# A change to a kernel

A Trainium2 kernel in raw Bass. Each change is traced through the code before it is run; then its result is given, and at the end why.

## The inputs

From the reference program:

~~~python
kernel_name = 'mk_seq_preln_d1_jaxref_r8_daf3a8'
~~~

The reference program's inputs, by name, type and shape:

~~~text
L0_attn_x: float32 [1, 2048, 256]
L0_attn_global_tokens: float32 [1, 16, 256]
L0_attn_ln_scale: float32 [256]
L0_attn_ln_bias: float32 [256]
L0_attn_Wq: float32 [256, 256]
L0_attn_Wk: float32 [256, 256]
L0_attn_Wv: float32 [256, 256]
L0_attn_Wo: float32 [256, 256]
L0_ffn_gate_w: float32 [64, 256]
L0_ffn_w_gate: float32 [64, 176, 256]
L0_ffn_w_up: float32 [64, 176, 256]
L0_ffn_w_down: float32 [64, 256, 176]
L0_ffn_sh_gate: float32 [352, 256]
L0_ffn_sh_up: float32 [352, 256]
L0_ffn_sh_down: float32 [256, 352]
~~~

## The kernel

This version passes the check below. Parts that the changes do not touch are left out, as marked.

~~~python
from contextlib import ExitStack
import concourse.bass as bass
from concourse import mybir
F32 = mybir.dt.float32
BF16 = mybir.dt.bfloat16
I32 = mybir.dt.int32
U32 = mybir.dt.uint32
ALU = mybir.AluOpType
ACT = mybir.ActivationFunctionType
AX = mybir.AxisListType
P = 128
T, D = 2048, 256
NT = T // P
DC = D // P
H, HD, G, WIN = 16, 16, 16, 32
BLK = 64
NB = P // BLK
WK = WIN + BLK
NK = WK + G
RG = 4
NJ = H // RG
HV = HD + 1
EX, TOPK, F, FS = 64, 6, 176, 352
CAP = 2 * ((T * TOPK + EX - 1) // EX)
MAIN = 256
TPE = CAP // P
FT = F - P
W1C = 2 * P + 64 + FT
META = D
ROW = 272
ZW = 2176
ZN = EX * P * ROW // (P * ZW)
LN_EPS = 1e-5
SM_SCALE = float(HD) ** -0.5
NEG = -1e30
BIG = 1 << 15
UN = 4
FC = 3
NL = 6
NTL = 2
# ... lines 41 to 46 stand in the diff
    def __init__(self, off, i=None, coef=0):
        self.off, self.i, self.coef = off, i, coef
    def __add__(self, n):
        return Step(self.off + n, self.i, self.coef)
    def __sub__(self, n):
# ... lines 52 to 59 left out
    def slot(self):
# ... lines 61 to 64 left out
    def first(self, n=1):
        return self.i is None and self.off < n
def build(nc, x, glob, ln_s, ln_b, wq, wk, wv, wo, gate, w1, w2, shg, shu, shd, out):
    rows = nc.dram_tensor("expert_rows", (EX * CAP, ROW), F32, kind="Internal").ap()
    acc_a = nc.dram_tensor("acc_a", (T + CAP, D), F32, kind="Internal").ap()
    acc_b = nc.dram_tensor("acc_b", (T + CAP, D), F32, kind="Internal").ap()
    with ExitStack() as ctx:
        def sb(name, shape, dt=F32):
            return ctx.enter_context(nc.sbuf_tensor(name, shape, dt))
        def sem(name):
            return ctx.enter_context(nc.semaphore(name))
        def sem2(name, n=2):
            return [sem(f"{name}{j}") for j in range(n)]
        PS = ctx.enter_context(nc.psum_tensor("PS", [P, 8, 512], F32))
# ... lines 79 to 83 left out
        ident = sb("ident", [P, P])
        tri = sb("tri", [P, P], BF16)
        ones = sb("ones", [P, P], BF16)
        mask = sb("mask", [P, NB, NK])
        parity = sb("parity", [P, 2])
        iota_e = sb("iota_e", [P, EX])
# ... lines 90 to 93 left out
        wq_s, wk_s, wv_s, wo_s = (sb(n, [P, DC, D]) for n in ("wq_s", "wk_s", "wv_s", "wo_s"))
        gate_s = sb("gate_s", [P, DC, EX])
# ... lines 96 to 107 left out
        res_scale = sb("res_scale", [P, NT])
        res_shift = sb("res_shift", [P, NT])
        stats3 = sb("stats3", [P, 6])
        mv3 = sb("mv3", [P, 2])
        rstd3 = sb("rstd3", [P, 1])
        veps = sb("veps", [P, 1])
# ... lines 114 to 118 left out
        VW = sb("VW", [P, UN, NB, H, HV])
        SMX = sb("SMX", [P, NT * D])
        SM = SMX[:, 0:2 * H * NK].rearrange("p (t h k) -> p t h k", t=2, h=H)
        XA = SMX[:, :].rearrange("p (t d) -> p t d", t=NT)
        smax = sb("smax", [P, 2, H])
        PT = sb("PT", [P, RG, NJ, P])
        rden = sb("rden", [P, H])
        AO = sb("AO", [P, 2, D])
        AOT = sb("AOT", [P, 2, DC, P])
        X1 = sb("X1", [P, NT, D])
        XR = sb("XR", [P, UN, ROW])
        X2T = sb("X2T", [P, NT, DC, P])
        gmax = sb("gmax", [P, 1])
        gexp = sb("gexp", [P, EX])
        gsum = sb("gsum", [P, 1])
        etop = sb("etop", [P, TOPK])
        esum = sb("esum", [P, 1])
        wsum = sb("wsum", [P, 1])
        winv = sb("winv", [P, 1])
        top = sb("top", [P, 8])
        topi = sb("topi", [P, 8], U32)
        hot = sb("hot", [P, 2, TOPK, EX], BF16)
        half = sb("half", [P, TOPK // 2, EX], BF16)
        hotp = sb("hotp", [P, TOPK, EX])
        M = sb("M", [P, 2, EX], BF16)
        Macc = sb("Macc", [P, EX], BF16)
        place = sb("place", [P, TOPK])
        over = sb("over", [P, TOPK])
        slotf = sb("slotf", [P, TOPK])
        slot = sb("slot", [P, UN, TOPK], I32)
# ... lines 149 to 153 left out
        TH2 = sb("TH2", [P, FC, 2 * P])
        SG2 = sb("SG2", [P, FC, 2 * P])
        SH2 = sb("SH2", [P, FC, 2 * P])
        W1 = sb("W1", [P, UN, DC, W1C])
        W2 = sb("W2", [P, UN, 2, D])
        XG = sb("XG", [P, UN, 2, ROW])
# ... lines 160 to 168 left out
        XB = sb("XB", [P, NT, D])
# ... lines 170 to 172 left out
        ident_ready, mask_ready = sem("ident_ready"), sem("mask_ready")
# ... lines 174 to 180 left out
        norm_ready = sem("norm_ready")
        stat1, var1_ready, xn_ready = sem("stat1"), sem("var1_ready"), sem("xn_ready")
        xt_done, xt_evac = sem("xt_done"), sem("xt_evac")
        aot_done, aot_evac = sem("aot_done"), sem("aot_evac")
        qk_done, qk_evac = sem("qk_done"), sem("qk_evac")
        vo_done, v_evac, x1_ready = sem("vo_done"), sem("v_evac"), sem("x1_ready")
        vw_loaded = sem2("vw_loaded", UN)
        s_done, s_read = sem("s_done"), sem("s_read")
        max_ready, exp_ready = sem("max_ready"), sem("exp_ready")
        pt_done, pt_evac, pv_done = sem("pt_done"), sem("pt_evac"), sem("pv_done")
# ... lines 191 to 197 stand in the diff
        pos_read = sem("pos_read")
        token_ready = sem("token_ready")
        slot_ready, slot_stored = sem("slot_ready"), sem2("slot_stored", UN)
        cnt_done, cmax_ready = sem("cnt_done"), sem("cmax_ready")
# ... lines 202 to 204 left out
        g2_done, u2_done, d2_done = sem("g2_done"), sem("u2_done"), sem("d2_done")
        th2_ready, sg2_ready, sh2_ready = sem("th2_ready"), sem("sg2_ready"), sem("sh2_ready")
        sh_mul, shd_done, sh_add = sem("sh_mul"), sem("shd_done"), sem("sh_add")
# ... lines 208 to 221 left out
        S_ps = PS[:, 0:4, 0:NJ * NK].rearrange("p g (j k) -> p g j k", j=NJ)
        SM_v = SM[:, :, :, :].rearrange("p t (g j) k -> p t g j k", g=RG)
        PT_ps = PS[0:NK, 0:4, :].rearrange("p g (j q) -> p g j q", j=NJ)
        AOT_ps = PS[:, 4, 0:D].rearrange("p (c q) -> p c q", c=DC)
        XT_ps = PS[:, 4, D:2 * D].rearrange("p (c q) -> p c q", c=DC)
        O_ps = PS[:, 4, 0:H * HV].rearrange("p (h v) -> p h v", h=H)
        X2T_ps = PS[:, 5, 0:D].rearrange("p (c q) -> p c q", c=DC)
        gate_ps = PS[:, 5, D:D + EX]
        pos_ps = PS[:, 5, D + EX:D + 2 * EX]
        cnt_ps = PS[:, 5, D + 2 * EX:D + 3 * EX]
        down_ps = PS[:, 6, 0:D]
        V_ps = PS[:, 6, 0:D]
        WO_ps = PS[:, 6, D:2 * D]
        u_ps = PS[:, 6, 0:FSP].rearrange("p (f t) -> p f t", f=FC)
        Q_ps = PS[:, 7, 0:D].rearrange("p (c q) -> p c q", c=DC)
        K_ps = PS[:, 7, D:2 * D].rearrange("p (c q) -> p c q", c=DC)
        g_ps = PS[:, 7, 0:FSP].rearrange("p (f t) -> p f t", f=FC)
        LB, LP, LC, LD, LE, LF = 1, 2, 3, 4, 5, 6
        def steps(step):
            for j in range(max(LP + NT + NPAIR + 1, NT + LF)):
                step(j)
        def live(b):
            return 0 <= b < NT
        def early(b):
            return 0 <= b < NL
        def pair_halves():
            yield 0, slice(0, 2)
            yield 1, slice(2, FC)
        def pair_ps(first, h):
            n = (2 - h) * 2 * P
            return PS[:, first + h, 0:n].rearrange("p (f t) -> p f t", t=2 * P)
        def vw_all(b):
            return 48 * (b // UN + 1) - (16 if b % UN == 0 else 0)
# ... lines 255 to 265 left out
        NE = 3
# ... lines 267 to 272 left out
        def _(sp):
# ... lines 274 to 289 left out
            def weights(e, j):
                sp.dma_start(W1[:, j], w1[bass.ds(e, 1)].rearrange("e p c n -> p (e c) n")).then_inc(ew_loaded[j], 16)
                sp.dma_start(W2[:, j, 0, :], w2[bass.ds(e, 1), 0:P].rearrange("e p n -> p (e n)")).then_inc(ew_loaded[j], 16)
                sp.dma_start(W2[0:FT, j, 1, :], w2[bass.ds(e, 1), P:F].rearrange("e p n -> p (e n)")).then_inc(ew_loaded[j], 16)
            slots = rows.rearrange("(e t p) r -> e p t r", t=TPE, p=P)
# ... lines 295 to 341 left out
            def held(v, q):
                return v[:, q * NQ:(q + 1) * NQ, :]
# ... lines 344 to 348 left out
                sp.dma_start(held(XB, q), quarter(acc_b, q)).then_inc(b_in[q], 16)
            for q in range(4):
                sp.wait_ge(sum_ready, q + 1)
                sp.dma_start(tokens(out, q), held(X1, q)).then_inc(out_stored, 16)
# ... lines 353 to 358 stand in the diff
                    pe.matmul(PS[:, 0, c * G:(c + 1) * G], wk_s[:, d, c * P:(c + 1) * P], gT[:, d, :],
                              start=(d == 0), stop=(d == DC - 1))
            for d in range(DC):
                mm = pe.matmul(PS[WK:NK, 1, 0:D], gT[:, d, :], wv_s[:, d, :], start=(d == 0), stop=(d == DC - 1),
                               tile_position=(0, WK))
            mm.then_inc(glob_done, 1)
            def step(s):
                a, b1, b2, c, d1, d2, e1, e2 = (s - k for k in (0, LB, LP, LC, LD, LE, LE, LF))
                if live(b1):
# ... lines 368 to 370 left out
                    else:
                        pe.wait_ge(s_read, RG * b1)
                    if b1 > 1:
                        pe.wait_ge(pt_evac, RG * (b1 - 1))
# ... lines 375 to 383 left out
                if live(d1):
                    pe.wait_ge(x2_ready, d1 + 1)
                    if d1 > 0:
                        pe.wait_ge(gexp_ready, d1)
                        pe.wait_ge(topi_ready, d1)
                    if d1 > 1:
                        pe.wait_ge(pos_read, d1 - 1)
                    for k in range(DC):
                        mm = pe.transpose(X2T_ps[:, k, :], XR[:, d1 % UN, k * P:(k + 1) * P], ident[:, :])
                    mm.then_inc(x2t_done, 1)
                if live(a):
                    pe.wait_ge(xn_ready, a + 1)
                    if c >= 0:
                        pe.wait_ge(ao_ready, c + 1)
                    if a == 0:
                        pe.wait_ge(ident_ready, 1)
                    else:
                        pe.wait_ge(xt_evac, a)
# ... lines 402 to 407 stand in the diff
                        mm = pe.transpose(AOT_ps[:, k, :], AO[:, c % 2, k * P:(k + 1) * P], ident[:, :])
                    mm.then_inc(aot_done, 1)
                if early(e2):
                    pe.wait_ge(sh_mul, e2 + 1)
# ... lines 412 to 425 left out
                def transposes(n):
                    pe.wait_ge(exp_ready, RG * b2 + n + 1)
# ... lines 428 to 437 left out
                if live(a) or live(c):
                    if a > 0:
                        pe.wait_ge(v_evac, min(a, NT))
                    if c > 0:
                        pe.wait_ge(x1_ready, c)
                    if early(e2):
                        pe.wait_ge(sh_add, e2 + 1)
# ... lines 445 to 448 left out
                if live(c):
                    pe.wait_ge(aot_evac, c + 1)
                    if c == 0:
                        pe.wait_ge(wog_loaded, 16 * 2)
                    for k in range(DC):
                        mm = pe.matmul(WO_ps, AOT[:, c % 2, k, :], wo_s[:, k, :], start=(k == 0), stop=(k == DC - 1))
                if live(a) or live(c):
                    mm.then_inc(vo_done, 1)
                if live(d1):
# ... lines 458 to 475 stand in the diff
                if live(a):
                    if a > 0:
                        pe.wait_ge(qk_evac, a)
                    else:
                        pe.wait_ge(wq_loaded, 16)
                    if early(e1):
                        pe.wait_ge(sg_ready, e1 + 1)
                    for ps, w in ((Q_ps, wq_s), (K_ps, wk_s)):
                        for k in range(DC):
                            for m in range(DC):
# ... lines 486 to 491 stand in the diff
                    if early(e2):
                        pe.wait_ge(sh_add, e2 + 1)
                    for f in range(FC):
                        for k in range(DC):
                            mm = pe.matmul(u_ps[:, f, :], shu_s[:, k, f * P:(f + 1) * P], X2T[:, e1, k, :],
                                           start=(k == 0), stop=(k == DC - 1))
                    mm.then_inc(u_done, 1)
                if live(b2):
                    pe.wait_ge(xt_evac, min(a + 1, NT))
                    if live(c):
                        pe.wait_ge(aot_evac, c + 1)
                    pe.wait_ge(vw_loaded[b2 % UN], vw_all(b2))
                    for n in range(RG):
                        pe.wait_ge(pt_evac, RG * b2 + n + 1)
                        for k in range(DC):
                            for e in range(2):
                                h = 8 * k + 2 * n + e
                                for q in range(NB):
                                    mm = pe.matmul(O_ps[q * BLK:(q + 1) * BLK, h, :],
# ... lines 511 to 517 stand in the diff
                else:
                    pe.wait_ge(sg2_ready, 2 * min(p, NPAIR))
                    if p > NPAIR:
                        pe.wait_ge(th2_ready, 2 * p)
                for h, fs in pair_halves():
                    for f in range(fs.start, fs.stop):
                        for k in range(DC):
# ... lines 525 to 533 stand in the diff
                                           X2T[:, b:b + 2, k, :], start=(k == 0), stop=(k == DC - 1))
                    mm.then_inc(u2_done, 1)
            def pair_down(p):
                pe.wait_ge(sh2_ready, 2 * p + 2)
                pe.wait_ge(sh_add, NL + 2 * p)
                for t in range(2):
                    for f in range(FC):
# ... lines 541 to 563 stand in the diff
                    pe.wait_ge(xg_loaded[e.slot], e.turn(16, 16 + base * 16 // UN))
                    if base or not e.first(2):
                        pe.wait_ge(et_evac, e.times(1, base - 1))
                    for t in range(nt):
                        for d in range(DC):
                            mm = pe.transpose(PS[:, e.odd, d * MAIN + t * P:d * MAIN + (t + 1) * P],
                                              XG[:, e.slot, t, d * P:(d + 1) * P], ident[:, :])
# ... lines 571 to 586 left out
                def down(e):
# ... lines 588 to 591 left out
                    for t in range(nt):
                        pe.matmul(PS[:, 5 + q, t * D:(t + 1) * D], HE[:, q, 0, t * P:(t + 1) * P], W2[:, j, 0, :],
                                  start=True, stop=False)
                        mm = pe.matmul(PS[:, 5 + q, t * D:(t + 1) * D], HE[:, q, 1, t * P:(t + 1) * P],
                                       W2[:, j, 1, :], start=False, stop=True)
                    mm.then_inc(dn_done, 1)
                def step(e):
                    if has(e + 1):
                        hidden(e + 1)
                    if has(e + 2):
                        rows_t(e + 2)
# ... lines 603 to 608 stand in the diff
            with pe.If(most > MAIN):
                experts(EX, TPE - MAIN // P)
                pe.wait_ge(cmax_ready, 1)
# ... lines 612 to 618 stand in the diff
        @block.scalar
        def _(act):
            chunk = "(c p) n -> p c n"
            for dst, src in ((gT, glob), (wk_s, wk), (wv_s, wv)):
                act.dma_start(dst[:, :, :], src.rearrange(chunk, p=P)).then_inc(gkv_loaded, 16)
            act.dma_start(wq_s[:, :, :], wq.rearrange(chunk, p=P)).then_inc(wq_loaded, 16)
            act.wait_ge(ident_ready, 1)
            act.activation(etop[:, 0:1], power[:, 0:1], ACT.Exp)
            act.wait_ge(dconst, 2)
            def normalise(a):
                if a in (0, 1, NQ):
                    act.wait_ge(norm_ready, min(a, 2) + 1)
                if a >= 2:
                    act.wait_ge(xt_done, a - 1)
                act.activation(XN[:, a % 2, :], X1[:, a, :], ACT.Identity,
                               bias=shift1[:, a:a + 1], scale=scale1[:, a:a + 1]).then_inc(xn_ready, 1)
# ... lines 635 to 650 left out
            def pt_copies(b, first):
                for n in (first, first + 1):
                    act.wait_ge(pt_done, RG * b + n + 1)
                    if b > 0:
                        act.wait_ge(pv_done, RG * (b - 1) + n + 1)
                    act.copy(PT[0:NK, n], PT_ps[:, n]).then_inc(pt_evac, 1)
            def step(s):
                a, b1, b2, c, d1, d2, e1 = (s - k for k in (0, LB, LP, LC, LD, LE, LE))
# ... lines 659 to 667 left out
                if live(a):
# ... lines 669 to 676 left out
                    for k in range(DC):
                        i = act.activation(xnT[:, a % 2, k, :], XT_ps[:, k, :], ACT.Identity,
                                           bias=lns[:, 1, k:k + 1], scale=lns[:, 0, k:k + 1])
# ... lines 680 to 708 left out
                if live(a):
# ... lines 710 to 720 left out
                    act.copy(KW[:, a % 2, :, 1, 0:WK], K_ps[:, :, BLK - WIN:P]).then_inc(qk_evac, 1)
                if live(d1):
                    act.wait_ge(gmax_ready, d1 + 1)
                    act.wait_ge(topi_ready, d1 + 1)
                    if live(d2):
                        act.wait_ge(pos_read, d2 + 1)
                    if d1 > 0:
                        act.wait_ge(wts_ready, d1)
                    act.activation(etop[:, :], top[:, 0:TOPK], ACT.Exp, bias=gmax[:, 0:1], accum_out=esum[:, 0:1])
                    act.activation(gexp[:, :], gate_ps, ACT.Exp, bias=gmax[:, 0:1],
                                   accum_out=gsum[:, 0:1]).then_inc(gexp_ready, 1)
# ... lines 732 to 749 stand in the diff
                n = nt * P
                def silus(e):
                    q = e.odd
                    act.wait_ge(gu_done, e.times(1, base + 1))
                    if base or not e.first(2):
                        act.wait_ge(h_ready, e.times(2, 2 * base - 2))
                    act.activation(SL[:, q, 0, 0:n], PS[:, 2 + q, 0:n], ACT.Silu).then_inc(silu_ready, 1)
                    act.wait_ge(gt_done, e.times(1, base + 1))
                    act.activation(SL[0:FT, q, 1, 0:n], PS[0:FT, TAIL[q], 0:n], ACT.Silu).then_inc(silu_ready, 1)
                def weighted(e):
                    act.wait_ge(dn_done, e.times(1, base + 1))
                    act.wait_ge(idx_ready, e.times(1, base + 1))
                    if base or not e.first(UN):
                        act.wait_ge(y_stored[e.slot], e.turn(16 * nt, base // UN * 32))
# ... lines 764 to 787 left out
        def _(dve):
# ... lines 789 to 808 left out
            for q, (first, n) in enumerate(PIECES):
# ... lines 810 to 812 left out
                for t in range(first, first + n):
                    dve.wait_ge(stat1, t + 1)
                    dve.bn_aggr(mv1[:, t, :], stats[:, t, :]).then_inc(var1_ready, 1)
# ... lines 816 to 830 left out
            def link(ins):
                linked[0] += 1
                ins.then_inc(dve_l, 1)
                dve.wait_ge(dve_l, linked[0])
# ... lines 835 to 840 stand in the diff
                    if b1 == 0:
                        dve.wait_ge(mask_ready, 1)
                        mk = mask[:, :, :].unsqueeze(1).broadcast_to([P, DC, NB, NK])
                    else:
                        mk = mask[:, 1, :].unsqueeze(1).broadcast_to([P, NJ, NK])
                    for g in range(RG):
                        if g % 2 == 0:
                            dve.wait_ge(s_done, 2 * b1 + g // 2 + 1)
                        if g == 0 and b1 >= 2:
                            dve.wait_ge(pt_done, RG * (b1 - 1))
# ... lines 851 to 853 left out
                        dve.scalar_tensor_tensor(out=sm, in0=sp_, scalar=SM_SCALE,
                                                 in1=mk,
                                                 op0=ALU.mult, op1=ALU.add).then_inc(s_read, 1)
                if early(e2):
                    dve.wait_ge(shd_done, e2 + 1)
                    dve.scalar_tensor_tensor(out=X1[:, e2, :], in0=down_ps, scalar=res_shift[:, e2:e2 + 1], in1=X1[:, e2, :],
                                             op0=ALU.add, op1=ALU.add).then_inc(sh_add, 1)
                if live(b1):
                    for k in range(2):
                        dve.wait_ge(s_read, RG * b1 + 2 * k + 2)
                        if k == 0 and b1 >= 2:
                            dve.wait_ge(exp_ready, RG * (b1 - 1))
                        h = slice(8 * k, 8 * k + 8)
                        dve.tensor_reduce(smax[:, b1 % 2, h], SM[:, b1 % 2, h, :], AX.X, ALU.max, negate=True)\
                           .then_inc(max_ready, 1)
                if early(e1):
                    dve.wait_ge(tanh_ready, e1 + 1)
                    if e1 > 0:
                        dve.wait_ge(sh_mul, e1)
# ... lines 873 to 933 stand in the diff
                    if e1 > 0:
                        dve.wait_ge(shd_done, e1)
# ... lines 936 to 947 stand in the diff
                    b = NL + 2 * p + t
# ... lines 949 to 980 stand in the diff
                n = nt * P
                def choices(e):
                    j = e.slot
                    link = Chain(dve_e, e, NE, base * NE)
                    dve.wait_ge(xg_loaded[j], e.turn(16, 16 + base // UN * 16))
                    if base or not e.first(UN):
                        dve.wait_ge(y_stored[j], e.turn(16 * nt, base // UN * 32))
                    idx, wts = (XG[:, j, 0:nt, META + k * TOPK:META + (k + 1) * TOPK] for k in range(2))
                    token = XG[:, j, 0:nt, META + 2 * TOPK]
# ... lines 990 to 995 left out
                    dve.scalar_tensor_tensor(out=dest[:, j, 0:nt], in0=lost[:, 0:nt], scalar=-1.0, in1=token,
                                             op0=ALU.add, op1=ALU.add).then_inc(idx_ready, 1)
# ... lines 998 to 1032 left out
            def add_a(q):
                x1, xa = (v[:, q * NQ:(q + 1) * NQ, :] for v in (X1, XA))
# ... lines 1035 to 1037 left out
            def add_b(q):
                x1, xb = (v[:, q * NQ:(q + 1) * NQ, :] for v in (X1, XB))
# ... lines 1040 to 1061 left out
        def _(pool):
            count = [0]
            def link(ins):
                count[0] += 1
                ins.then_inc(cst, 1)
                pool.wait_ge(cst, count[0])
# ... lines 1068 to 1111 left out
            def step(s):
                c, d1, d2 = s - LC, s - LD, s - LE
                if live(c):
                    pool.wait_ge(var_ready, c + 1)
                    if c > 0:
                        pool.wait_ge(x2_ready, c)
                    pool.tensor_tensor(rstd3[:, :], veps[:, :], power[:, 0:1], ALU.pow).then_inc(rstd_ready, 1)
                if c * 2 in range(ZN):
                    for k in (2 * c, 2 * c + 1):
                        zero_piece(pool, 2, k).then_inc(tile_zeroed[2], 16)
                if live(d1):
                    if d1 >= UN:
                        pool.wait_ge(slot_stored[d1 % UN], 96 * (d1 // UN))
# ... lines 1125 to 1131 stand in the diff
                    pool.tensor_tensor(Macc[:, :], Macc[:, :], M[:, d2 % 2, :], ALU.add).then_inc(macc_ready, 1)
                    if d2 < TPE:
                        pool.wait_ge(tile_zeroed[d2], 16 * ZN)
                    pool.wait_ge(slot_ready, d2 + 1)
                    pool.wait_ge(wts_ready, d2 + 1)
                    pool.wait_ge(token_ready, d2 + 1)
                    for k in range(TOPK):
                        pool.indirect_dma_start(rows, bass.IndirectOffsetOnAxis(ap=slot[:, d2 % UN, k:k + 1], axis=0),
                                                XR[:, d2 % UN, :], None, bounds_check=EX * CAP - 1,
                                                oob_is_err=False).then_inc(slot_stored[d2 % UN], 16)
            steps(step)
            for t in range(UN):
                pool.wait_ge(slot_stored[t], 96 * NT // UN)
# ... lines 1145 to 1215 left out
~~~

## The check

Each version is built for the chip and then run in the instruction-level simulator with its race detector on. The run must end, and the outputs must be finite and agree with the reference within bounds. A version can fail by a data race, a semaphore race, a deadlock, NaN or inf, wrong values, a read of memory that it has not written, or a refusal by the build. The simulator fills memory that was never written with NaN and refuses most reads of bytes that still belong to an earlier tile. The race detector takes semaphore waits and drains, with what follows from them, as order. Queue order serves between TensorE's matmuls and transposes, except in the row-tile case below; on another engine it does not order a compute instruction's write after an earlier compute instruction's read, whatever the distance. It also counts as data races, when nothing orders them, two engines on one PSUM bank and 32-partition quadrant, reads included; two matmuls from different row tiles of one tiling mode into one bank and quadrant; and two Pool instructions in which different Q7 cores both read or both write the same 16 partitions, the cores being counted from each operand's start partition. A wait on an engine's compute instruction covers its earlier compute instructions. Most reads of SBUF or PSUM bytes last written under another tensor's name are refused, padding included.

## Change 1, to the kernel above

~~~diff
--- before.py
+++ after.py
@@ -41,6 +41,7 @@
 NPAIR = (NT - NL - NTL) // 2
 NTP = NTL // 2
 NQ = NT // 4
+WARM = (10, 3, 5)
 PIECES = ((0, 1), (1, 3), (4, 4), (8, 4), (12, 4))
 FSP = FC * P
 class Step:
@@ -191,7 +192,7 @@
         ao_ready, x2_ready = sem("ao_ready"), sem("x2_ready")
         var_ready, rstd_ready = sem("var_ready"), sem("rstd_ready")
         x2t_done, x2t_evac = sem("x2t_done"), sem("x2t_evac")
-        gp_done = sem("gp_done")
+        gate_done, pos_done = sem("gate_done"), sem("pos_done")
         gmax_ready, gexp_ready, topi_ready = sem("gmax_ready"), sem("gexp_ready"), sem("topi_ready")
         choice_ready, wts_ready = sem("choice_ready"), sem("wts_ready")
         m_ready, macc_ready = sem("m_ready"), sem("macc_ready")
@@ -353,6 +354,11 @@
             sp.wait_ge(out_stored, 16 * 4)
         @block.tensor
         def _(pe):
+            def warm(n):
+                for _ in range(n):
+                    pe.matmul(PS[:, 5, 0:P], ident[:, :], ident[:, :], start=True, stop=True)
+            pe.wait_ge(ident_ready, 1)
+            warm(WARM[0])
             pe.wait_ge(gkv_loaded, 16 * 3)
             for c in range(DC):
                 for d in range(DC):
@@ -402,6 +408,8 @@
                     for k in range(DC):
                         mm = pe.transpose(XT_ps[:, k, :], XN[:, a % 2, k * P:(k + 1) * P], ident[:, :])
                     mm.then_inc(xt_done, 1)
+                    if a < LP:
+                        warm(WARM[1])
                 if live(c):
                     pe.wait_ge(ao_ready, c + 1)
                     for k in range(DC):
@@ -458,18 +466,13 @@
                     pe.wait_ge(x2t_evac, d1 + 1)
                     for k in range(DC):
                         mm = pe.matmul(gate_ps, X2T[:, d1, k, :], gate_s[:, k, :], start=(k == 0), stop=(k == DC - 1))
+                    mm.then_inc(gate_done, 1)
                 if live(d2):
                     pe.wait_ge(m_ready, d2 + 1)
                     if d2 > 0:
                         pe.wait_ge(macc_ready, d2)
-                    if not live(d1):
-                        pe.wait_ge(gexp_ready, NT)
-                        pe.wait_ge(topi_ready, NT)
-                        pe.wait_ge(pos_read, d2)
                     pe.matmul(pos_ps, tri[:, :], M[:, d2 % 2, :], start=True, stop=False)
-                    mm = pe.matmul(pos_ps, ones[:, :], Macc[:, :], start=False, stop=True)
-                if live(d1) or live(d2):
-                    mm.then_inc(gp_done, 1)
+                    pe.matmul(pos_ps, ones[:, :], Macc[:, :], start=False, stop=True).then_inc(pos_done, 1)
                 if live(b2):
                     transposes(2)
                     transposes(3)
@@ -486,6 +489,8 @@
                                 mm = pe.matmul(ps[:, k, :], w[:, m, k * P:(k + 1) * P], xnT[:, a % 2, m, :],
                                                start=(m == 0), stop=(m == DC - 1))
                     mm.then_inc(qk_done, 1)
+                    if a < LP:
+                        warm(WARM[2])
                 if early(e1):
                     pe.wait_ge(v_evac, min(a + 1, NT))
                     pe.wait_ge(x1_ready, min(c + 1, NT))
@@ -511,7 +516,7 @@
                                                    PT[0:NK, n, NB * k + q, e * BLK:(e + 1) * BLK],
                                                    VW[0:NK, b2 % UN, q, h, :], start=True, stop=True)
                         mm.then_inc(pv_done, 1)
-            def pair_first(p):
+            def pair_gate(p):
                 b = NL + 2 * p
                 if p == 0:
                     pe.wait_ge(pt_evac, RG * NT)
@@ -525,9 +530,11 @@
                             mm = pe.matmul(pair_ps(0, h)[:, f - fs.start, :], shg_s[:, k, f * P:(f + 1) * P],
                                            X2T[:, b:b + 2, k, :], start=(k == 0), stop=(k == DC - 1))
                     mm.then_inc(g2_done, 1)
+            def pair_up(p, halves):
+                b = NL + 2 * p
                 if p > 0:
                     pe.wait_ge(sh2_ready, 2 * p)
-                for h, fs in pair_halves():
+                for h, fs in halves:
                     for f in range(fs.start, fs.stop):
                         for k in range(DC):
                             mm = pe.matmul(pair_ps(2, h)[:, f - fs.start, :], shu_s[:, k, f * P:(f + 1) * P],
@@ -541,23 +548,99 @@
                         mm = pe.matmul(PS[:, 7, t * D:(t + 1) * D], SH2[:, f, t * P:(t + 1) * P], shd_s[:, f, :],
                                        start=(f == 0), stop=(f == FC - 1))
                 mm.then_inc(d2_done, 1)
-            def drain(s):
-                p = s - LP - NT
-                if 1 <= p <= NPAIR:
-                    pair_down(p - 1)
-                if 0 <= p < NPAIR:
-                    pair_first(p)
-            def both(s):
+            for s in range(NT + 1):
                 step(s)
-                if s == NT + LE:
+            B = NT - 1
+            def placed(d2):
+                pe.wait_ge(m_ready, d2 + 1)
+                pe.wait_ge(macc_ready, d2)
+                pe.wait_ge(pos_read, d2)
+                pe.matmul(pos_ps, tri[:, :], M[:, d2 % 2, :], start=True, stop=False)
+                pe.matmul(pos_ps, ones[:, :], Macc[:, :], start=False, stop=True).then_inc(pos_done, 1)
+            def rows_turned(d1):
+                pe.wait_ge(x2_ready, d1 + 1)
+                pe.wait_ge(x2t_evac, d1)
+                for k in range(DC):
+                    mm = pe.transpose(X2T_ps[:, k, :], XR[:, d1 % UN, k * P:(k + 1) * P], ident[:, :])
+                mm.then_inc(x2t_done, 1)
+            def scored(d1):
+                pe.wait_ge(x2t_evac, d1 + 1)
+                pe.wait_ge(gexp_ready, d1)
+                pe.wait_ge(topi_ready, d1)
+                for k in range(DC):
+                    mm = pe.matmul(gate_ps, X2T[:, d1, k, :], gate_s[:, k, :], start=(k == 0), stop=(k == DC - 1))
+                mm.then_inc(gate_done, 1)
+            def attended_turned(c):
+                pe.wait_ge(ao_ready, c + 1)
+                for k in range(DC):
+                    mm = pe.transpose(AOT_ps[:, k, :], AO[:, c % 2, k * P:(k + 1) * P], ident[:, :])
+                mm.then_inc(aot_done, 1)
+            def projected(c):
+                pe.wait_ge(aot_evac, c + 1)
+                pe.wait_ge(x1_ready, c)
+                for k in range(DC):
+                    mm = pe.matmul(WO_ps, AOT[:, c % 2, k, :], wo_s[:, k, :], start=(k == 0), stop=(k == DC - 1))
+                mm.then_inc(vo_done, 1)
+            def turned(n):
+                pe.wait_ge(exp_ready, RG * B + n + 1)
+                pe.wait_ge(pt_evac, RG * (B - 1) + n + 1)
+                for k in range(NJ):
+                    mm = pe.transpose(PT_ps[:, n, k, :], SM[:, B % 2, NJ * n + k, :], ident[:, :])
+                mm.then_inc(pt_done, 1)
+            def values():
+                pe.wait_ge(aot_evac, B)
+                pe.wait_ge(vw_loaded[B % UN], vw_all(B))
+                for n in range(RG):
+                    pe.wait_ge(pt_evac, RG * B + n + 1)
+                    for k in range(DC):
+                        for e in range(2):
+                            h = 8 * k + 2 * n + e
+                            for q in range(NB):
+                                mm = pe.matmul(O_ps[q * BLK:(q + 1) * BLK, h, :],
+                                               PT[0:NK, n, NB * k + q, e * BLK:(e + 1) * BLK],
+                                               VW[0:NK, B % UN, q, h, :], start=True, stop=True)
+                    mm.then_inc(pv_done, 1)
+            first, second = ([v] for v in pair_halves())
+            turned(0)
+            turned(1)
+            placed(B - 3)
+            rows_turned(B - 2)
+            attended_turned(B - 1)
+            turned(2)
+            turned(3)
+            projected(B - 1)
+            scored(B - 2)
+            values()
+            pair_gate(0)
+            placed(B - 2)
+            rows_turned(B - 1)
+            attended_turned(B)
+            pair_up(0, first)
+            projected(B)
+            scored(B - 1)
+            pair_up(0, second)
+            pair_gate(1)
+            placed(B - 1)
+            pair_up(1, first)
+            rows_turned(B)
+            pair_up(1, second)
+            scored(B)
+            pair_down(0)
+            pair_gate(2)
+            placed(B)
+            pair_up(2, pair_halves())
+            pair_down(1)
+            for p in range(3, NPAIR):
+                pair_gate(p)
+                pair_up(p, pair_halves())
+                if p == NPAIR - 1:
                     pe.wait_ge(macc_ready, NT)
                     pe.wait_ge(pos_read, NT)
                     pe.matmul(cnt_ps, ones[:, :], Macc[:, :], start=True, stop=True).then_inc(cnt_done, 1)
-                drain(s)
-            steps(both)
+                pair_down(p - 1)
             pe.wait_ge(cmax_ready, 1)
-            pe.wait_ge(sh_add, NT - NTL)
             most = pe.value_load(cmax[0:1, 0:1], min_val=0, max_val=T)
+            pair_down(NPAIR - 1)
             def experts(base, nt):
                 n = nt * P
                 def rows_t(e):
@@ -603,6 +686,8 @@
                     down(e)
                 rows_t(Step(0))
                 rows_t(Step(1))
+                if not base:
+                    pe.wait_ge(sh_add, NT - NTL)
                 hidden(Step(0))
                 in_flight(pe, step)
             experts(0, MAIN // P)
@@ -612,7 +697,8 @@
             with pe.Else():
                 pe.wait_ge(cmax_ready, 1)
             for p in range(NPAIR, NPAIR + NTP):
-                pair_first(p)
+                pair_gate(p)
+                pair_up(p, pair_halves())
                 if p > NPAIR:
                     pair_down(p - 1)
             pair_down(NPAIR + NTP - 1)
@@ -732,18 +818,43 @@
                 if live(b1):
                     exps(b1, 2)
                     exps(b1, 3)
-            def drain(s):
-                p = s - LP - NT
-                if 0 <= p < NPAIR:
-                    for h, fs in pair_halves():
-                        act.wait_ge(g2_done, 2 * p + h + 1)
-                        if p > 0:
-                            act.wait_ge(sg2_ready, 2 * (p - 1) + h + 1)
-                        act.activation(TH2[:, fs, :], pair_ps(0, h), ACT.Tanh, scale=0.5).then_inc(th2_ready, 1)
-            def both(s):
+            for s in range(NT + 1):
                 step(s)
-                drain(s)
-            steps(both)
+            B = NT - 1
+            def rows_out(d1):
+                act.wait_ge(x2t_done, d1 + 1)
+                act.copy(X2T[:, d1], X2T_ps).then_inc(x2t_evac, 1)
+            def attended_out(c):
+                act.wait_ge(aot_done, c + 1)
+                act.wait_ge(vo_done, c + LC - 1)
+                act.copy(AOT[:, c % 2], AOT_ps).then_inc(aot_evac, 1)
+            def router_exps(d1):
+                act.wait_ge(gmax_ready, d1 + 1)
+                act.wait_ge(topi_ready, d1 + 1)
+                act.wait_ge(wts_ready, d1)
+                act.activation(etop[:, :], top[:, 0:TOPK], ACT.Exp, bias=gmax[:, 0:1], accum_out=esum[:, 0:1])
+                act.activation(gexp[:, :], gate_ps, ACT.Exp, bias=gmax[:, 0:1],
+                               accum_out=gsum[:, 0:1]).then_inc(gexp_ready, 1)
+            def pair_tanh(p):
+                for h, fs in pair_halves():
+                    act.wait_ge(g2_done, 2 * p + h + 1)
+                    if p > 0:
+                        act.wait_ge(sg2_ready, 2 * (p - 1) + h + 1)
+                    act.activation(TH2[:, fs, :], pair_ps(0, h), ACT.Tanh, scale=0.5).then_inc(th2_ready, 1)
+            rows_out(B - 2)
+            attended_out(B - 1)
+            pt_copies(B, 0)
+            pt_copies(B, 2)
+            router_exps(B - 2)
+            pair_tanh(0)
+            rows_out(B - 1)
+            attended_out(B)
+            router_exps(B - 1)
+            pair_tanh(1)
+            rows_out(B)
+            router_exps(B)
+            for p in range(2, NPAIR):
+                pair_tanh(p)
             act.wait_ge(cmax_ready, 1)
             most = act.value_load(cmax[0:1, 0:1], min_val=0, max_val=T)
             def experts(base, nt):
@@ -835,6 +946,69 @@
             def signal(ins, sm, value):
                 ins.then_inc(sm, 1)
                 dve.wait_ge(sm, value)
+            def residual(c):
+                dve.wait_ge(vo_done, c + LC + 1)
+                if c in (0, 1, NQ):
+                    dve.wait_ge(norm_ready, min(c, 2) + 1)
+                x1 = X1[:, c, :]
+                signal(dve.scalar_tensor_tensor(out=x1, in0=x1, scalar=res_scale[:, c:c + 1], in1=WO_ps,
+                                                op0=ALU.mult, op1=ALU.add), x1_ready, c + 1)
+                link(dve.bn_stats(stats3[:, :], x1))
+                if c > 0:
+                    dve.wait_ge(x2_ready, c)
+                link(dve.bn_aggr(mv3[:, :], stats3[:, :]))
+                dve.tensor_scalar(veps[:, :], mv3[:, 1:2], LN_EPS, None, ALU.add).then_inc(var_ready, 1)
+            def weights(d2):
+                wts = XR[:, d2 % UN, META + TOPK:META + 2 * TOPK]
+                dve.wait_ge(gexp_ready, d2 + 1)
+                link(dve.scalar_tensor_tensor(out=wsum[:, :], in0=gsum[:, :], scalar=1e-20, in1=esum[:, :],
+                                              op0=ALU.mult, op1=ALU.add))
+                link(dve.reciprocal(winv[:, :], wsum[:, :]))
+                dve.tensor_scalar(wts, etop[:, :], winv[:, 0:1], None, ALU.mult).then_inc(wts_ready, 1)
+            def marks(d2):
+                dve.wait_ge(pos_done, d2 + 1)
+                signal(dve.tensor_tensor(hotp[:, :, :], hot[:, d2 % 2],
+                                         pos_ps.unsqueeze(1).broadcast_to([P, TOPK, EX]), ALU.mult), pos_read, d2 + 1)
+            def choice(d1):
+                dve.wait_ge(gate_done, d1 + 1)
+                if d1 > 0:
+                    dve.wait_ge(gexp_ready, d1)
+                link(dve.max(top[:, :], gate_ps))
+                dve.tensor_scalar(gmax[:, :], top[:, 0:1], -1.0, None, ALU.mult).then_inc(gmax_ready, 1)
+                signal(dve.max_index(topi[:, :], top[:, :], gate_ps), topi_ready, d1 + 1)
+            def slots(d2):
+                link(dve.tensor_reduce(place[:, :], hotp[:, :, :], AX.X, ALU.add))
+                link(dve.tensor_scalar(over[:, :], place[:, :], float(CAP - 1), float(BIG), ALU.is_gt, ALU.mult))
+                link(dve.scalar_tensor_tensor(out=slotf[:, :], in0=XR[:, d2 % UN, META:META + TOPK], scalar=float(CAP),
+                                              in1=place[:, :], op0=ALU.mult, op1=ALU.add))
+                if d2 >= UN:
+                    dve.wait_ge(slot_stored[d2 % UN], 96 * (d2 // UN))
+                signal(dve.tensor_tensor(slot[:, d2 % UN, :], slotf[:, :], over[:, :], ALU.add), slot_ready, d2 + 1)
+            def lists(d1):
+                idx = XR[:, d1 % UN, META:META + TOPK]
+                link(dve.tensor_copy(idx, topi[:, 0:TOPK]))
+                if d1 >= 2:
+                    dve.wait_ge(macc_ready, d1 - 1)
+                n = TOPK // 2
+                link(dve.tensor_tensor(hot[:, d1 % 2], iota_e[:, :].unsqueeze(1).broadcast_to([P, TOPK, EX]),
+                                       idx.unsqueeze(2).broadcast_to([P, TOPK, EX]), ALU.is_equal))
+                link(dve.tensor_tensor(half[:, :, :], hot[:, d1 % 2, 0:n, :], hot[:, d1 % 2, n:2 * n, :], ALU.add))
+                link(dve.tensor_tensor(half[:, 0, :], half[:, 0, :], half[:, 1, :], ALU.add))
+                signal(dve.tensor_tensor(M[:, d1 % 2, :], half[:, 0, :], half[:, 2, :], ALU.add), m_ready, d1 + 1)
+            def rows(c):
+                dve.wait_ge(var_ready, c + 1)
+                dve.wait_ge(rstd_ready, c + 1)
+                if c >= UN:
+                    dve.wait_ge(slot_stored[c % UN], 96 * (c // UN))
+                dve.tensor_scalar(XR[:, c % UN, 0:D], X1[:, c, :], mv3[:, 0:1], rstd3[:, 0:1],
+                                  ALU.subtract, ALU.mult).then_inc(x2_ready, 1)
+            def attended(b2):
+                dve.wait_ge(pv_done, RG * (b2 + 1))
+                if b2 >= 2:
+                    dve.wait_ge(aot_done, b2 - 1)
+                link(dve.reciprocal(rden[:, :], O_ps[:, :, HD]))
+                dve.tensor_tensor(AO[:, b2 % 2, :].rearrange("p (h v) -> p h v", h=H), O_ps[:, :, 0:HD],
+                                  rden[:, :].unsqueeze(2).broadcast_to([P, H, HD]), ALU.mult).then_inc(ao_ready, 1)
             def step(s):
                 b1, b2, c, d1, d2, e1, e2 = (s - k for k in (LB, LP, LC, LD, LE, LE, LF))
                 if live(b1):
@@ -873,61 +1047,18 @@
                     dve.scalar_tensor_tensor(out=SG1[:, :, :], in0=TH[:, :, :], scalar=1.0, in1=g_ps,
                                              op0=ALU.add, op1=ALU.mult).then_inc(sg_ready, 1)
                 if live(c):
-                    dve.wait_ge(vo_done, c + LC + 1)
-                    if c in (0, 1, NQ):
-                        dve.wait_ge(norm_ready, min(c, 2) + 1)
-                    x1 = X1[:, c, :]
-                    signal(dve.scalar_tensor_tensor(out=x1, in0=x1, scalar=res_scale[:, c:c + 1], in1=WO_ps,
-                                                    op0=ALU.mult, op1=ALU.add), x1_ready, c + 1)
-                    link(dve.bn_stats(stats3[:, :], x1))
-                    if c > 0:
-                        dve.wait_ge(x2_ready, c)
-                    link(dve.bn_aggr(mv3[:, :], stats3[:, :]))
-                    dve.tensor_scalar(veps[:, :], mv3[:, 1:2], LN_EPS, None, ALU.add).then_inc(var_ready, 1)
+                    residual(c)
                 if live(d2):
-                    wts = XR[:, d2 % UN, META + TOPK:META + 2 * TOPK]
-                    dve.wait_ge(gexp_ready, d2 + 1)
-                    link(dve.scalar_tensor_tensor(out=wsum[:, :], in0=gsum[:, :], scalar=1e-20, in1=esum[:, :],
-                                                  op0=ALU.mult, op1=ALU.add))
-                    link(dve.reciprocal(winv[:, :], wsum[:, :]))
-                    dve.tensor_scalar(wts, etop[:, :], winv[:, 0:1], None, ALU.mult).then_inc(wts_ready, 1)
+                    weights(d2)
+                    marks(d2)
+                if live(d1):
+                    choice(d1)
                 if live(d2):
-                    dve.wait_ge(gp_done, d2 + 2)
-                    signal(dve.tensor_tensor(hotp[:, :, :], hot[:, d2 % 2],
-                                             pos_ps.unsqueeze(1).broadcast_to([P, TOPK, EX]), ALU.mult), pos_read, d2 + 1)
+                    slots(d2)
                 if live(d1):
-                    idx = XR[:, d1 % UN, META:META + TOPK]
-                    dve.wait_ge(gp_done, d1 + 1)
-                    if d1 > 0:
-                        dve.wait_ge(gexp_ready, d1)
-                    link(dve.max(top[:, :], gate_ps))
-                    dve.tensor_scalar(gmax[:, :], top[:, 0:1], -1.0, None, ALU.mult).then_inc(gmax_ready, 1)
-                    signal(dve.max_index(topi[:, :], top[:, :], gate_ps), topi_ready, d1 + 1)
-                if live(d2):
-                    link(dve.tensor_reduce(place[:, :], hotp[:, :, :], AX.X, ALU.add))
-                    link(dve.tensor_scalar(over[:, :], place[:, :], float(CAP - 1), float(BIG), ALU.is_gt, ALU.mult))
-                    link(dve.scalar_tensor_tensor(out=slotf[:, :], in0=XR[:, d2 % UN, META:META + TOPK], scalar=float(CAP),
-                                                  in1=place[:, :], op0=ALU.mult, op1=ALU.add))
-                    if d2 >= UN:
-                        dve.wait_ge(slot_stored[d2 % UN], 96 * (d2 // UN))
-                    signal(dve.tensor_tensor(slot[:, d2 % UN, :], slotf[:, :], over[:, :], ALU.add), slot_ready, d2 + 1)
-                if live(d1):
-                    link(dve.tensor_copy(idx, topi[:, 0:TOPK]))
-                    if d1 >= 2:
-                        dve.wait_ge(macc_ready, d1 - 1)
-                    n = TOPK // 2
-                    link(dve.tensor_tensor(hot[:, d1 % 2], iota_e[:, :].unsqueeze(1).broadcast_to([P, TOPK, EX]),
-                                           idx.unsqueeze(2).broadcast_to([P, TOPK, EX]), ALU.is_equal))
-                    link(dve.tensor_tensor(half[:, :, :], hot[:, d1 % 2, 0:n, :], hot[:, d1 % 2, n:2 * n, :], ALU.add))
-                    link(dve.tensor_tensor(half[:, 0, :], half[:, 0, :], half[:, 1, :], ALU.add))
-                    signal(dve.tensor_tensor(M[:, d1 % 2, :], half[:, 0, :], half[:, 2, :], ALU.add), m_ready, d1 + 1)
+                    lists(d1)
                 if live(c):
-                    dve.wait_ge(var_ready, c + 1)
-                    dve.wait_ge(rstd_ready, c + 1)
-                    if c >= UN:
-                        dve.wait_ge(slot_stored[c % UN], 96 * (c // UN))
-                    dve.tensor_scalar(XR[:, c % UN, 0:D], X1[:, c, :], mv3[:, 0:1], rstd3[:, 0:1],
-                                      ALU.subtract, ALU.mult).then_inc(x2_ready, 1)
+                    rows(c)
                 if early(e1):
                     dve.wait_ge(sg_ready, e1 + 1)
                     dve.wait_ge(u_done, e1 + 1)
@@ -936,12 +1067,7 @@
                     dve.scalar_tensor_tensor(out=SH[:, :, :], in0=SG1[:, :, :], scalar=0.5, in1=u_ps,
                                              op0=ALU.mult, op1=ALU.mult).then_inc(sh_mul, 1)
                 if live(b2):
-                    dve.wait_ge(pv_done, RG * (b2 + 1))
-                    if b2 >= 2:
-                        dve.wait_ge(aot_done, b2 - 1)
-                    link(dve.reciprocal(rden[:, :], O_ps[:, :, HD]))
-                    dve.tensor_tensor(AO[:, b2 % 2, :].rearrange("p (h v) -> p h v", h=H), O_ps[:, :, 0:HD],
-                                      rden[:, :].unsqueeze(2).broadcast_to([P, H, HD]), ALU.mult).then_inc(ao_ready, 1)
+                    attended(b2)
             def pair_add(p):
                 dve.wait_ge(d2_done, p + 1)
                 for t in range(2):
@@ -949,32 +1075,64 @@
                     dve.scalar_tensor_tensor(out=X1[:, b, :], in0=PS[:, 7, t * D:(t + 1) * D],
                                              scalar=res_shift[:, b:b + 1], in1=X1[:, b, :],
                                              op0=ALU.add, op1=ALU.add).then_inc(sh_add, 1)
-            def drain(s):
-                p = s - LP - NT
-                if 1 <= p <= NPAIR:
-                    pair_add(p - 1)
-                if 0 <= p < NPAIR:
-                    for h, fs in pair_halves():
-                        dve.wait_ge(th2_ready, 2 * p + h + 1)
-                        if p > 0:
-                            dve.wait_ge(sh2_ready, 2 * (p - 1) + h + 1)
-                        dve.scalar_tensor_tensor(out=SG2[:, fs, :], in0=TH2[:, fs, :], scalar=1.0, in1=pair_ps(0, h),
-                                                 op0=ALU.add, op1=ALU.mult).then_inc(sg2_ready, 1)
-                    for h, fs in pair_halves():
-                        dve.wait_ge(u2_done, 2 * p + h + 1)
-                        dve.wait_ge(sg2_ready, 2 * p + h + 1)
-                        if p > 0:
-                            dve.wait_ge(d2_done, p)
-                        dve.scalar_tensor_tensor(out=SH2[:, fs, :], in0=SG2[:, fs, :], scalar=0.5, in1=pair_ps(2, h),
-                                                 op0=ALU.mult, op1=ALU.mult).then_inc(sh2_ready, 1)
-            def both(s):
+            def pair_product(p):
+                for h, fs in pair_halves():
+                    dve.wait_ge(th2_ready, 2 * p + h + 1)
+                    if p > 0:
+                        dve.wait_ge(sh2_ready, 2 * (p - 1) + h + 1)
+                    dve.scalar_tensor_tensor(out=SG2[:, fs, :], in0=TH2[:, fs, :], scalar=1.0, in1=pair_ps(0, h),
+                                             op0=ALU.add, op1=ALU.mult).then_inc(sg2_ready, 1)
+            def pair_hidden(p):
+                for h, fs in pair_halves():
+                    dve.wait_ge(u2_done, 2 * p + h + 1)
+                    dve.wait_ge(sg2_ready, 2 * p + h + 1)
+                    if p > 0:
+                        dve.wait_ge(d2_done, p)
+                    dve.scalar_tensor_tensor(out=SH2[:, fs, :], in0=SG2[:, fs, :], scalar=0.5, in1=pair_ps(2, h),
+                                             op0=ALU.mult, op1=ALU.mult).then_inc(sh2_ready, 1)
+            for s in range(NT + 1):
                 step(s)
-                if s == NT + LE:
+            B = NT - 1
+            weights(B - 3)
+            marks(B - 3)
+            slots(B - 3)
+            residual(B - 1)
+            choice(B - 2)
+            lists(B - 2)
+            attended(B)
+            rows(B - 1)
+            weights(B - 2)
+            marks(B - 2)
+            slots(B - 2)
+            pair_product(0)
+            residual(B)
+            choice(B - 1)
+            lists(B - 1)
+            pair_hidden(0)
+            rows(B)
+            weights(B - 1)
+            marks(B - 1)
+            slots(B - 1)
+            pair_product(1)
+            pair_hidden(1)
+            choice(B)
+            lists(B)
+            pair_add(0)
+            weights(B)
+            marks(B)
+            slots(B)
+            pair_product(2)
+            pair_hidden(2)
+            pair_add(1)
+            for p in range(3, NPAIR):
+                pair_product(p)
+                pair_hidden(p)
+                if p == NPAIR - 1:
                     dve.wait_ge(cnt_done, 1)
                     link(dve.tensor_reduce(cmaxf[:, :], cnt_ps, AX.X, ALU.max))
                     dve.tensor_copy(cmax[:, :], cmaxf[:, :]).then_inc(cmax_ready, 1)
-                drain(s)
-            steps(both)
+                pair_add(p - 1)
+            pair_add(NPAIR - 1)
             dve.wait_ge(cmax_ready, 1)
             most = dve.value_load(cmax[0:1, 0:1], min_val=0, max_val=T)
             def experts(base, nt, first):
@@ -1125,7 +1283,7 @@
                     pool.tensor_copy(XR[:, d1 % UN, META + 2 * TOPK:META + 2 * TOPK + 1], token1[:, d1:d1 + 1])\
                         .then_inc(token_ready, 1)
                 if live(d2):
-                    pool.wait_ge(gp_done, d2 + 2)
+                    pool.wait_ge(pos_done, d2 + 1)
                     pool.wait_ge(m_ready, d2 + 1)
                     if d2 > 0:
                         pool.wait_ge(macc_ready, d2)
~~~

### Trace

1. The diff, hunk by hunk.
- `WARM = (10, 3, 5)`: a new constant.
- `gp_done` becomes `gate_done` and `pos_done`.
- PE prologue: `warm(n)` writes `PS[:, 5, 0:P]` from `ident`, after `ident_ready`.
- PE step: warm matmuls for a = 0 and 1, after `xt_done` and after `qk_done`.
- PE gate and position matmuls: separate increments; the `not live(d1)` waits go.
- `pair_first` splits into `pair_gate` and `pair_up`.
- The PE tail is hand-ordered after `range(NT + 1)`, with `placed`, `rows_turned`, `scored`, `attended_turned`, `projected`, `turned` and `values`.
- The `sh_add` wait moves behind the first `rows_t` calls, and `pair_down(NPAIR - 1)` follows the `cmax` load.
- ACT tail: `rows_out`, `attended_out`, `router_exps`, `pair_tanh`.
- DVE: the step body moves into functions, and the tail is hand-ordered.
- Pool waits `pos_done, d2 + 1`.

2. Warm matmuls. They write bank 5 columns 0 to 127, which belong to `X2T_ps`. The first X2T transpose is at s = 4 (d1 = 0), while warms end at s = 1. Could another engine be on bank 5 then? The ACT copy of X2T waits `x2t_done`, and DVE waits `gate_done`; both come after the warms on PE. `ident` is covered by `pe.wait_ge(ident_ready, 1)`. The output is 128 fp32 columns in one bank, and the warm result has no reader. The next writer, the X2T transpose, overwrites it. Closed.

3. Semaphore split in the steps. At s = 4, gate(0) gives `gate_done` 1. At s = 5, gate(1) gives 2 and pos(0) gives `pos_done` 1. Can DVE read `gate_ps` of d1 = 1 while PE still writes `pos_ps` for d2 = 0 in the same bank? DVE runs `marks(0)`, whose `dve.wait_ge(pos_done, d2 + 1)` comes before `choice(1)`. That wait covers both matmuls. For d1 = 0 no position matmul follows in that step. Pool's `pos_done, d2 + 1` names the same matmul as the old `gp_done, d2 + 2`. Closed.

4. Counts at the join. Steps 0 to 16 leave b1 finished at 15, b2 at 14, c at 13, d1 at 12 and d2 at 11. The tail has B = 15. It runs b2 = 15, c = 14 and 15, d1 = 13, 14 and 15, and d2 = 12 to 15. `vo_done` is 17 after s = 16; `projected(14)` makes 18, and `residual(14)` wants 14 + 3 + 1 = 18. `placed(12)` is the 13th position, and `marks(12)` wants 13. The counts agree.

5. Bank 5 in the passing steps. It holds X2T, gate, pos and cnt. The ACT instruction `act.activation(gexp[:, :], gate_ps, ACT.Exp, ...)` reads bank 5 on all four quadrants. In a step, PE's next writes to bank 5 are the transposes of d1, guarded by `pe.wait_ge(gexp_ready, d1)`, and the position matmul comes later. So every PE write follows the previous tile's `gexp`. Without a live d1, the removed code waited `gexp_ready, NT`.

6. The tail's first bank-5 write, `placed(12)`. It waits `m_ready` 13, `macc_ready` 12 and `pos_read` 12. It must not overlap `gexp` of tile 12, which gives `gexp_ready` 13. Does any wait imply 13? `m_ready` 13 is the end of DVE `lists(12)`, and before it `choice(12)` waits only `gexp_ready` 12. The preceding `turned(1)` wants `exp_ready` 62. `exps(b1, 2)` and `exps(b1, 3)` stand after `gexp` in ACT's step; the lower two calls lie in omitted lines, all above `gexp`. So 62 does not cover it. Because part of that block is omitted, a fully printed instance is tested next.

7. `placed(13)` against `router_exps(13)`, all printed. ACT tail order: `rows_out(13)`, `attended_out(14)`, `pt_copies(15, 0)`, `pt_copies(15, 2)`, `router_exps(13)`, `pair_tanh(0)`. The read of `gate_ps` increments `gexp_ready` to 14.
PE reaches `placed(13)` after `scored(13)`, `values()` and `pair_gate(0)`. Its latest ACT waits:
- `scored(13)`: `x2t_evac` 14 and `gexp_ready` 13. The count 13 belongs to tile 12.
- `values()` and `pair_gate(0)`: `pt_evac` 64, which is the last of `pt_copies(15, 2)`, before `router_exps(13)`.
None covers `gexp_ready` 14.

8. Could another engine carry the order into `placed(13)`?
- `m_ready` 14 comes from `lists(13)`. DVE's order is `choice(13)`, `lists(13)`, `attended(15)`, `rows(14)`, `weights(13)`. The first wait on `gexp_ready` 14 is in `weights(13)`, after `m_ready` 14. `choice(13)` waits only 13.
- `macc_ready` 13 comes from Pool at d2 = 12, which waits `pos_done` 13, `m_ready` 13 and `macc_ready` 12 before the add. Its `wts_ready` wait stands after the add, and is for tile 12 anyway.
- `pos_read` 13 comes from `marks(12)`, earlier than `choice(13)`.
So `pe.matmul(pos_ps, tri[:, :], M[:, d2 % 2, :], ...)` has no order against ACT's read of `gate_ps`. Both start only after `choice(13)`: ACT waits `topi_ready` 14, and PE waits for `lists(13)`. Timing alone usually leaves ACT room to finish, but it is no wait. The columns differ: gate is 256 to 319 and pos is 320 to 383. The bank and quadrants are the same, and the Trainium skill's PSUM page says collisions go by bank × quadrant even for disjoint columns, and that nothing arbitrates. This is a PSUM bank conflict.

9. Is it isolated? `rows_turned(14)` waits `x2_ready` 15 and `x2t_evac` 14. DVE `rows(14)` also precedes `weights(13)`, so these transposes are uncovered against the same `gexp`. For `placed(14)` the intervening `pair_gate(1)` waits `sg2_ready` 2, hence `th2_ready` 2 from `pair_tanh(0)`, which is before `router_exps(14)`. `gexp_ready` 15 is again uncovered. For `placed(15)`, `pair_gate(2)` waits `sg2_ready` 4, hence `pair_tanh(1)`, which precedes `rows_out(15)` and `router_exps(15)`. `gexp_ready` 16 is uncovered there too.

10. Deadlock. `values()` precedes `pair_gate(0)`, and DVE `attended(15)` needs `pv_done` 64, which is met. `rows(14)` follows, freeing `rows_turned(14)`. `projected(15)` needs `x1_ready` 15 from `residual(14)`, which is earlier on DVE. `pair_up(1)` wants `sh2_ready` 2 from `pair_hidden(0)`. `pair_down(0)` wants 2 as well, and `pair_add(0)` comes after `lists(15)`, whose gate matmul precedes `pair_down(0)`. NPAIR = 4: the count matmul at p = 3 wants `macc_ready` and `pos_read` 16, both produced earlier. DVE gives `cmax_ready` before `pair_add(3)`, so PE can issue `pair_down(3)`. No cycle is seen.

11. The moved `sh_add` wait. `rows_t(0)` and `rows_t(1)` write banks 0 and 1. `pair_down(3)` waited `sh2_ready` 8, which follows SG2's reads of those banks. The bank 7 reads are covered by `sh_add` 14 before `hidden`. Closed.

12. Weighing. Warm-up, counts, progress and the expert entry hold. The hand-ordered tail lost the `gexp_ready` wait ahead of its position matmuls. The omitted ACT lines can only affect the first instance; tiles 13 to 15 are fully printed and have no ordering path. The missing order holds on every schedule, so a detector working by waits should report PE against ACT on bank 5, even though the numbers would probably be right.

Verdict before the run: it fails with a data race (chance of passing: 10 in 100).

### Result

The version failed with a data race.

~~~text
PsumBankConflict: PSUM bank conflict (core 0): PE WRITE(PS) and the earlier Activation READ(PS) both use PSUM bank 5, partitions 0-31, and nothing orders them: the earlier instruction is Activation instruction #530 and engine PE is only synchronized with Activation instructions through #528.
Prior Instruction I-4236 : ACT Activation out=[dt.float32@gexp_set:[[64, 128], [1, 64]], dt.float32@gsum_set:[[1, 128], [1, 1]]] in=[dt.float32@PS_set+2816:[[4096, 128], [1, 64]], dt.float32@gmax_set:[[1, 128], [1, 1]], 1, 0] func=ActivationFunctionType.Exp  update:S[gexp_ready]++1
Current Instruction I-2480 :  PE Matmult wait:S[pos_read]>=12 out=[dt.float32@PS_set+2880:[[4096, 128], [1, 64]]] in=[dt.bfloat16@M_set:[[128, 128], [1, 64]], dt.bfloat16@tri_set:[[128, 128], [1, 128]]] start_tensor_calc=True stop_tensor_calc=False tile_size=(128, 128) tile_position=(0, 0) 
~~~

## Trying a fix

Steps 6 to 9 found it: `pos_read` 12 marks PE's `placed(12)`; Activation #530 is the bank-5 `gexp` read, beyond PE's #528. `placed` needs `gexp_ready, d2 + 1`. Likewise `rows_turned(d1)` needs `pos_read, d1`: DVE's `rows(d1)` precedes the `marks(d1 - 1)` read.

~~~diff
--- before.py
+++ after.py
@@ -553,4 +553,5 @@
             B = NT - 1
             def placed(d2):
+                pe.wait_ge(gexp_ready, d2 + 1)
                 pe.wait_ge(m_ready, d2 + 1)
                 pe.wait_ge(macc_ready, d2)
@@ -559,4 +560,5 @@
                 pe.matmul(pos_ps, ones[:, :], Macc[:, :], start=False, stop=True).then_inc(pos_done, 1)
             def rows_turned(d1):
+                pe.wait_ge(pos_read, d1)
                 pe.wait_ge(x2_ready, d1 + 1)
                 pe.wait_ge(x2t_evac, d1)
~~~

Each `placed` now follows its tile's `gexp`, and each `rows_turned` also follows the last `marks` read, which orders `rows_out` after it. Counts 13 to 16 and 13 to 15 come from work whose PE inputs are issued earlier, so no cycle appears. The risk left is a hidden conflict in the hand-ordered tail or in left-out lines; the printed bank reuses hold when recounted. Chance of passing: 86 in 100.

The patched version passed the check.

The run confirms that both added waits together leave no reported conflict and no deadlock; it was not a chip run. The patch cures the fault and keeps the hand-ordered tail. It gives up any overlap of `placed` with its tile's `gexp`, and of `rows_turned` with the preceding `marks`. The `rows_turned` wait is reasoned from the code, and no run tested it alone. No further place to mend shows in the printed lines.

## Why change 1 failed

Before the change, the transposes of the next tile waited for `gexp` and stood ahead of the position matmul, and the last tile had `gexp_ready, NT`. The tail put `placed` first and left that wait in `scored`. The Trainium skill's PSUM page decides by bank and quadrant, even at disjoint columns. It adds that the hardware raises an error and colliding reads mostly get wrong data, so a chip would be harmed whenever the two overlap. That overlap was not run.

The trace in hindsight. Step 8 decided it. Step 6 left tile 12 open because part of the ACT block was omitted, and the message settles that doubt. Step 7 proved the same fault on tile 13 from printed lines. The instances at tiles 13 to 15 and the `rows_turned(14)` fault of step 9 were not reported; recounted, they follow from the code. The wait now in `placed` orders all of them, since each `rows_turned` follows the `placed` of the tile before. The trace did not list the DVE read of `pos_ps` in `marks` against the next `rows_turned`: `x2_ready` comes before that read in DVE's tail. The patched version adds `pos_read, d1` there. It leaves the lines cleared in steps 2 and 11 as they were, and its run ended, as step 10 expected.

To carry over. When a software-pipelined loop's tail is reordered by hand, list for each PSUM bank and quadrant the accesses by other engines that now stand next to each access, reads included and whether or not the line itself moved, and check that waits order each such pair, directly or through another engine, also where the columns differ.
